# A change to a kernel

A Trainium2 kernel in raw Bass. Each change is traced through the code before it is run; then its result is given, and at the end why.

## The inputs

From the reference program:

~~~python
kernel_name = 'mk_seq_postln_d1_jaxref_r4_ce4fcf'
_drawn_inputs = setup_inputs
def setup_inputs(seed: int=0):
    np.random.seed(seed)
    _w = jnp.asarray
    def _L0_attn_setup():
        import jax, jax.numpy as jnp
        import numpy as np
        B, N, D = (2, 512, 256)
        H, FD, HD = (16, 16, 64)
        ENC = 128
        EPS = 1e-12
        RD = 4.0
        RRD = 2.0
        R2 = float(np.sqrt(2.0))
        def taylor_exp(x):
            x2 = (x[..., :, None] * x[..., None, :]).reshape(*x.shape[:-1], FD * FD) / R2
            return jnp.concatenate([jnp.ones_like(x[..., :1]), x / RRD, x2 / RD], axis=-1)
        key = jax.random.key(seed)
        ks = jax.random.split(key, 7)
        s = 1.0 / np.sqrt(D)
        x = jax.random.normal(ks[0], (B, N, D), dtype=jnp.float32)
        Wq = jax.random.normal(ks[1], (H * FD, D), dtype=jnp.float32) * s
        Wk = jax.random.normal(ks[2], (H * FD, D), dtype=jnp.float32) * s
        Wv = jax.random.normal(ks[3], (H * HD, D), dtype=jnp.float32) * s
        Wk_enc = jax.random.normal(ks[4], (H * FD, D), dtype=jnp.float32) * s
        Wv_enc = jax.random.normal(ks[5], (H * HD, D), dtype=jnp.float32) * s
        Wout = jax.random.normal(ks[6], (D, H * HD), dtype=jnp.float32) * s
        return {'x': x, 'Wq': Wq, 'Wk': Wk, 'Wv': Wv, 'Wk_enc': Wk_enc, 'Wv_enc': Wv_enc, 'Wout': Wout}
    _L0_attn_in = _L0_attn_setup()
    def _L0_ffn_setup():
        import jax, jax.numpy as jnp
        import numpy as np
        E, H, I = (8, 256, 1024)
        B, S = (4, 512)
        key = jax.random.key(seed)
        k0, k1, k2, k3 = jax.random.split(key, 4)
        s = 0.02
        return {'hidden_states': jax.random.normal(k0, (B, S, H), dtype=jnp.float32), 'w1': jax.random.normal(k1, (E, H, I), dtype=jnp.float32) * s, 'b1': jnp.zeros((E, I), dtype=jnp.float32), 'w2': jax.random.normal(k2, (E, I, H), dtype=jnp.float32) * s, 'b2': jnp.zeros((E, H), dtype=jnp.float32), 'wr': jax.random.normal(k3, (H, E), dtype=jnp.float32) * s, 'br': jnp.zeros((E,), dtype=jnp.float32)}
    _L0_ffn_in = _L0_ffn_setup()
    _d = {'L0_attn_x': _L0_attn_in['x'], 'L0_attn_Wq': _L0_attn_in['Wq'], 'L0_attn_Wk': _L0_attn_in['Wk'], 'L0_attn_Wv': _L0_attn_in['Wv'], 'L0_attn_Wk_enc': _L0_attn_in['Wk_enc'], 'L0_attn_Wv_enc': _L0_attn_in['Wv_enc'], 'L0_attn_Wout': _L0_attn_in['Wout'], 'L0_ffn_w1': _L0_ffn_in['w1'], 'L0_ffn_b1': _L0_ffn_in['b1'], 'L0_ffn_w2': _L0_ffn_in['w2'], 'L0_ffn_b2': _L0_ffn_in['b2'], 'L0_ffn_wr': _L0_ffn_in['wr'], 'L0_ffn_br': _L0_ffn_in['br']}
    _x0 = _d['L0_attn_x']
    _d['L0_attn_x'] = jax.random.normal(jax.random.fold_in(jax.random.key(seed), 1), (8, 512, 256), dtype=_x0.dtype)
    del _x0
    return _d
def setup_inputs(seed=0):
    import zlib
    import numpy as np
    out = dict(_drawn_inputs(seed))
    spreads = {'L0_ffn_b1': (0.0, 0.409), 'L0_ffn_b2': (0.0, 0.1), 'L0_ffn_br': (0.0, 0.1)}
    factors = {}
    for name, (base, spread) in spreads.items():
        noise = np.random.default_rng([zlib.crc32(name.encode()), seed]).standard_normal(out[name].shape)
        drawn = base * np.exp(spread * noise) if base else spread * noise
        out[name] = jnp.asarray(drawn.astype(out[name].dtype))
    for name, factor in factors.items():
        out[name] = (out[name] * factor).astype(out[name].dtype)
    return out
~~~

## The kernel

This version passes the check below. Parts that the changes do not touch are left out, as marked.

~~~python
from contextlib import ExitStack
import numpy as np
import concourse.bass as bass
from concourse import mybir
F32 = mybir.dt.float32
F32R = mybir.dt.float32r
BF16 = mybir.dt.bfloat16
I32 = mybir.dt.int32
ALU = mybir.AluOpType
ACT = mybir.ActivationFunctionType
AX = mybir.AxisListType
P = 128
B, N, D = 8, 512, 256
H, FD, HD = 16, 16, 64
NT = N // P
KD = D // P
PAIRS = H // 2
PM = 4
NK = N + P
E, I = 8, 1024
TOK = B * N
TT = TOK // P
IC = I // P
SLOTS = TT + E - 1
CQ = float(1.0 / (4.0 * np.sqrt(2.0)))
HALF_ROOT = float(np.sqrt(0.5))
EPS_Z, EPS_LN = 1e-12, 1e-5
SKIP = 2 * TOK
UNITS, GAPS, WIDTH = 4, 32, 1792
UNIT_BLOCKS = [[(NT, 0, 0)], [(0, 0, 0)], [(3, 384, 0), (1, 128, 128)], [(2, 256, 0)]]
UNIT_AT, UNIT_COLS = [0, 512, 1024, 1536], [512, 512, 512, 256]
FIXED, FIXES = [1, 3, 5, 7], 7
RING, ATT, INV = 4, 12, 4
V_LATE_AT = {0: 0, 2: 1, 4: 2, 5: 3, 6: 4}
QK_AT = {10: 0, 12: 1, 14: 2, 16: 3, 18: 4}
OUT_AT = {15: 0, 20: 1, 21: 2, 22: 3}
V_EARLY_AT = {23: 0, 24: 1, 25: 2, 26: 3, 27: 4}
TURN_AT, ROUTER_AT = {28: 0, 29: 1}, 30
XH_GAP, XL_GAP = 7, 8
INVERT_GAP, NORM_GAP, MOMENTS_GAP, CENTRE_GAP, RSTD_GAP = 1, 6, 24, 26, 25
COPY_UNIT, DEN_UNIT = 3, 2
QH = N // 2
def piece_numbers():
    order = []
    for b in range(B):
        for g in range(GAPS):
            if g in V_LATE_AT:
                order.append((b, "v", NT + 1 + V_LATE_AT[g]))
            if g in QK_AT and b + 1 < B:
                order.append((b + 1, "qk", QK_AT[g]))
            if g in OUT_AT and b > 0:
                order.append((b - 1, "out", OUT_AT[g]))
            if g in V_EARLY_AT and b + 1 < B:
                order.append((b + 1, "v", V_EARLY_AT[g]))
            if g in TURN_AT and b > 0:
                order.append((b - 1, "turn", TURN_AT[g]))
            if g == ROUTER_AT and b > 0:
                order.append((b - 1, "router", 0))
    order += [(B - 1, "turn", k) for k in range(2)] + [(B - 1, "router", 0)]
    return {key: n for n, key in enumerate(order)}
PIECE_NO = piece_numbers()
def attention_and_experts(nc, xT_in, x_in, wqk_in, wv_in, wo_in, w1_in, b1_in, w2_in, b2_in, wr_in, br_in, out):
    ybuf = nc.dram_tensor("attention_rows", [TOK + 1, D], F32).ap()
    inv_rows = nc.dram_tensor("inv_rows", [H, N], F32).ap()
    k_rows = nc.dram_tensor("k_rows", [2, H, 4, FD, NK], F32).ap()
    q_rows = nc.dram_tensor("q_rows", [2, H, 4, FD, N], F32).ap()
    with ExitStack() as ctx:
        def sem(name):
            return ctx.enter_context(nc.semaphore(name))
        logits = ctx.enter_context(nc.sbuf_tensor("logits", [P, TT, E], F32))
        ident = ctx.enter_context(nc.sbuf_tensor("ident", [P, P], F32))
        tables = (
            ctx.enter_context(nc.sbuf_tensor("falling", [P, E], F32)),
            ctx.enter_context(nc.sbuf_tensor("tile_starts", [P, TT], F32)),
            ctx.enter_context(nc.sbuf_tensor("count128", [P, P], F32)),
            ctx.enter_context(nc.sbuf_tensor("before", [P, P], BF16)),
            ctx.enter_context(nc.sbuf_tensor("ones", [P, P], BF16)),
            ctx.enter_context(nc.sbuf_tensor("ones32", [P, TT], F32)),
# ... lines 79 to 82 left out
def attention(nc, sem, xT_in, x_in, wqk_in, wv_in, wo_in, wr_in, br_in, ybuf, inv_rows, k_rows, q_rows,
              logits, ident, tables):
    falling, tile_starts, count128, before, ones, ones32 = tables
    with ExitStack() as ctx:
        def sb(name, shape, dt=F32):
            return ctx.enter_context(nc.sbuf_tensor(name, shape, dt))
        def ps(name, shape):
            return ctx.enter_context(nc.psum_tensor(name, shape, F32))
# ... lines 91 to 98 left out
        kh, kl = sb("kh", [P, 2, NK], F32R), sb("kl", [P, 2, NK], F32R)
        qop = sb("qop", [P, RING, N], F32R)
        kop = sb("kop", [P, RING, NK], F32R)
        values = sb("values", [P, NT + 1, I])
        w = sb("w", [P, 2, 2, WIDTH])
        wsum = sb("wsum", [P, 2, 2, N])
        att = sb("att", [P, ATT, N])
        den_sb = sb("den_sb", [P, QH])
        inv = sb("inv", [P, INV, N])
        y = sb("y", [P, NT, D])
        yT = sb("yT", [P, NT * KD, P])
        mask = sb("mask", [P, 2 * P])
        onehot = sb("onehot", [P, 63])
        of_pair = sb("of_pair", [P, PAIRS])
        of_group = sb("of_group", [P, 2, P])
        stats = sb("stats", [P, NT, 6])
        mv = sb("mv", [P, NT, 2])
        eps, minus_half = sb("y_eps", [P, 1]), sb("y_minus_half", [P, 1])
        rstd = sb("rstd", [P, NT])
        zrow = den_sb[0:1, :]
        slot = [ps("slot0", [P, 2, N]), ps("slot1", [P, 2, N])]
        osum = [ps("osum0", [P, N]), ps("osum1", [P, N])]
        den = ps("den", [P, N])
        piece = ps("piece", [P, N])
        w_loaded = [sem(f"w_loaded{i}") for i in range(7)]
        small_loaded = sem("small_loaded")
        w_split = sem("w_split")
        consts, zeroed, filled, router_made = sem("consts"), sem("zeroed"), sem("filled"), sem("router_tables")
        xT_loaded, y_loaded = sem("xT_loaded"), sem("y_loaded")
        x_split = sem("x_split")
        kq_sent = sem("kq_sent")
        op_ready = [sem(f"op_ready{i}") for i in range(RING // 2)]
        scored, squared, w_ready, wsummed = sem("scored"), sem("squared"), sem("w_ready"), sem("wsummed")
        weighed, att_copied = sem("weighed"), sem("att_copied")
        den_full, den_copied = sem("den_full"), sem("den_copied")
        inverted, inv_out = sem("inverted"), sem("inv_out")
        inv_loaded = [sem(f"inv_loaded{i}") for i in range(INV // 2)]
        normalised = sem("normalised")
        piece_full, piece_read = sem("piece_full"), sem("piece_read")
        qk_hi = sem("qk_hi")
        first_full, first_low, first_copied = sem("first_full"), sem("first_low"), sem("first_copied")
        paired, picked, spread, out_full, out_read = (sem(n) for n in ("paired", "picked", "spread", "out_full",
                                                                       "out_read"))
        y_step, rstd_step, y_ready = sem("y_step"), sem("rstd_step"), sem("y_ready")
        y_stored = sem("y_stored")
        STEPS = 2 * NT
        first_bank = [slot[0][:, 0, :], slot[0][:, 1, :], slot[1][:, 0, :], slot[1][:, 1, :], osum[0][:, :],
                      osum[1][:, :], den[:, :], piece[:, :], osum[0][:, :], osum[1][:, :]]
        spread_bank = [den, osum[0]]
        def staged(n):
            return att[:, 8 + n, :] if n < 3 else att[:, 2 * (n - 3):2 * (n - 3) + 2, :]
        def out_bank(t):
            return slot[t // 2][:, t % 2, 0:D]
        def nth(b, kind, i):
            return PIECE_NO[b, kind, i]
        block = ctx.enter_context(nc.Block())
        @block.sync
        def _(sp):
            def load_x(b):
                if b > 0:
                    sp.wait_ge(x_split, 2 * b)
                sp.dma_start(xT[:, :, :], xT_in[b]).then_inc(xT_loaded, 16)
            def load_rows(b):
                if b > 0:
                    sp.wait_ge(y_stored, 16 * b)
                    sp.wait_ge(piece_full, nth(b - 1, "turn", 1) + 1)
                sp.dma_start(y[:, :, :], x_in[b]).then_inc(y_loaded, 16)
            def send(b, m):
                if b >= 2:
                    for r in range(RING // 2):
                        sp.wait_ge(op_ready[r], 64 * (b - 1))
                heads = slice(8 * m, 8 * m + 8)
                def low_made(i):
                    if b == 0:
                        sp.wait_ge(first_low, i + 1)
                    else:
                        sp.wait_ge(piece_read, nth(b, "qk", i) + 1)
# ... lines 176 to 187 left out
            def gather(b, g):
                n = b * PAIRS // 2 + g
                sp.wait_ge(kq_sent, 128 * (2 * b + g // 2 + 1))
                if n >= RING // 2:
                    sp.wait_ge(scored, UNITS * 2 * (n - RING // 2 + 1))
                at, heads = n * 2 % RING, slice(4 * g, 4 * g + 4)
                sp.dma_start(kop[:, at:at + 2, :].bitcast(F32),
                             k_rows[b % 2, heads].rearrange("(p s) c i n -> (s c i) p n", p=2))\
                    .then_inc(op_ready[n % 2], 16)
                sp.dma_start(qop[:, at:at + 2, :].bitcast(F32),
                             q_rows[b % 2, heads].rearrange("(p s) c i n -> (s c i) p n", p=2))\
                    .then_inc(op_ready[n % 2], 16)
            def store_inverse(b):
                sp.wait_ge(inverted, b + 1)
                if b > 0:
                    for i in range(len(inv_loaded)):
                        sp.wait_ge(inv_loaded[i], 32 * b * PAIRS // (2 * len(inv_loaded)))
                for s in range(2):
                    for c in range(2):
                        at = 32 * (2 * s + c)
                        sp.dma_start(inv_rows[PAIRS * s:PAIRS * s + PAIRS, QH * c:QH * c + QH],
                                     den_sb[at:at + PAIRS, :]).then_inc(inv_out, 16)
            def load_inverse(b, g):
                n = b * PAIRS // 2 + g
                if n >= INV // 2:
                    sp.wait_ge(normalised, 2 * (n - INV // 2 + 1))
                at = 2 * n % INV
                sp.wait_ge(inv_out, 64 * (b + 1))
                for s in range(2):
                    rows = inv_rows[PAIRS * s + 2 * g:PAIRS * s + 2 * g + 2, :]
                    sp.dma_start(inv[HD * s:HD * s + HD, at:at + 2, :],
                                 rows.partition_broadcast(HD)).then_inc(inv_loaded[n % (INV // 2)], 16)
            def store_rows(b):
                sp.wait_ge(y_ready, NT * (b + 1))
                sp.dma_start(ybuf[1:TOK + 1, :].rearrange("(b t p) d -> b p t d", p=P, t=NT)[b],
                             y[:, :, :]).then_inc(y_stored, 16)
# ... lines 224 to 259 left out
        def _(pool):
            pool.memset(den_sb[:, :], 0.0).then_inc(zeroed, 1)
            pool.memset(ident[:, :], 0.0).then_inc(filled, 1)
            pool.memset(mask[:, :], 1.0).then_inc(filled, 1)
            pool.memset(onehot[:, :], 0.0).then_inc(filled, 1)
            pool.memset(eps[:, :], EPS_LN).then_inc(filled, 1)
# ... lines 266 to 268 left out
            pool.affine_select(out=ident[:, :], in_=ident[:, :], compare_op=ALU.not_equal, fill=1.0, base=0,
                               pattern=[[-1, P]], channel_multiplier=1).then_inc(consts, 1)
            pool.affine_select(out=mask[:, :].rearrange("p (b c) -> p b c", b=2),
                               in_=mask[:, :].rearrange("p (b c) -> p b c", b=2), compare_op=ALU.is_ge, fill=0.0,
                               base=0, pattern=[[0, 2], [1, P]], channel_multiplier=-1).then_inc(consts, 1)
            pool.memset(onehot[:, 31:32], 1.0).then_inc(consts, 1)
# ... lines 275 to 292 left out
            def add_blocks(n, u):
                src, dst = w[:, n % 2, :, :], wsum[:, n % 2, :, :]
                pool.wait_ge(w_ready, FIXES * n + FIXED[u])
                if u == 1:
                    if n >= 2:
                        pool.wait_ge(den_full, n - 1)
                    pool.tensor_tensor(dst, src[:, :, 0:N], src[:, :, N:2 * N], ALU.add).then_inc(wsummed, 1)
                elif u == 2:
                    pool.wait_ge(wsummed, 4 * n + 1)
                    pool.tensor_tensor(dst[:, :, P:N], dst[:, :, P:N], src[:, :, 2 * N + P:3 * N],
                                       ALU.add).then_inc(wsummed, 1)
                    pool.wait_ge(wsummed, 4 * n + 2)
                    pool.tensor_tensor(dst[:, :, 3 * P:N], dst[:, :, 3 * P:N], src[:, :, 2 * N:2 * N + P],
                                       ALU.add).then_inc(wsummed, 1)
                else:
                    pool.wait_ge(wsummed, 4 * n + 3)
                    pool.tensor_tensor(dst[:, :, 2 * P:N], dst[:, :, 2 * P:N], src[:, :, 3 * N:WIDTH],
                                       ALU.add).then_inc(wsummed, 1)
            def deviation(b):
                pool.wait_ge(y_step, STEPS * (b + 1))
                pool.tensor_tensor(rstd[:, :], mv[:, :, 1], eps[:, :].to_broadcast([P, NT]),
                                   ALU.add).then_inc(rstd_step, 1)
                pool.wait_ge(rstd_step, 2 * b + 1)
                pool.tensor_tensor(rstd[:, :], rstd[:, :], minus_half[:, :].to_broadcast([P, NT]),
                                   ALU.pow).then_inc(rstd_step, 1)
            for u in range(1, UNITS):
                add_blocks(0, u)
            for b in range(B):
                for g in range(GAPS):
                    n, u = b * PAIRS + g // UNITS + 1, g % UNITS
                    if n < B * PAIRS and u > 0:
                        add_blocks(n, u)
                    if b > 0 and g == RSTD_GAP:
                        deviation(b - 1)
            deviation(B - 1)
        @block.scalar
        def _(act):
            def square(n, u):
                at, cols = UNIT_AT[u], UNIT_COLS[u]
                act.wait_ge(scored, UNITS * n + u + 1)
                if n >= 2:
                    act.wait_ge(weighed, UNITS * (n - 2) + u + 1)
                    act.wait_ge(wsummed, 4 * (n - 1))
                act.activation(w[:, n % 2, :, at:at + cols], slot[u % 2][:, :, 0:cols], ACT.Square,
                               bias=HALF_ROOT).then_inc(squared, 1)
            def copy_first(t):
                act.wait_ge(first_full, 5 + t + 1)
                act.activation(values[:, t, 0:512], first_bank[5 + t], ACT.Copy).then_inc(first_copied, 1)
            def copy_values(b, c, t):
                act.wait_ge(piece_full, nth(b, "v", 5 * c + t) + 1)
                act.activation(values[:, t, 512 * c:512 * c + 512], piece[:, :], ACT.Copy).then_inc(piece_read, 1)
            def high_qk(b, i):
                if b == 0:
                    act.wait_ge(first_full, i + 1)
                else:
                    act.wait_ge(piece_full, nth(b, "qk", i) + 1)
                if i == 0 and b > 0:
                    act.wait_ge(kq_sent, 256 * b)
                dst = (qh[:, 0, :], kh[:, 0, 0:N], kh[:, :, N:NK], qh[:, 1, :], kh[:, 1, 0:N])[i]
                bank = first_bank[i] if b == 0 else piece[:, :]
                src = bank[:, 0:2 * P].rearrange("p (m n) -> p m n", m=2) if i == 2 else bank
                act.activation(dst, src, ACT.Copy, scale=CQ if i in (0, 3) else 1.0).then_inc(qk_hi, 1)
            def copy_att(n):
                act.wait_ge(weighed, UNITS * (n + 1))
                if n == 0:
                    act.wait_ge(w_split, 22)
                if n >= ATT:
                    act.wait_ge(piece_full, nth((n - ATT) // PAIRS, "out", NT - 1) + 1)
                act.activation(att[:, n % ATT, :], osum[n % 2][:, :], ACT.Copy).then_inc(att_copied, 1)
            def copy_den(b):
                act.wait_ge(den_full, PAIRS * (b + 1))
                if b > 0:
                    act.wait_ge(inv_out, 64 * b)
                else:
                    act.wait_ge(small_loaded, 64)
                act.activation(den_sb[:, :], den[:, 0:QH], ACT.Identity, bias=EPS_Z).then_inc(den_copied, 1)
            act.wait_ge(xT_loaded, 16)
            act.activation(xh[:, :, :], xT[:, :, :], ACT.Copy).then_inc(x_split, 1)
# ... lines 371 to 376 left out
            for b in range(B):
                for g in range(GAPS):
                    p, u = g // UNITS, g % UNITS
                    if g - 1 in V_LATE_AT:
                        copy_values(b, 1, V_LATE_AT[g - 1])
                    if b + 1 < B and g - 1 in QK_AT:
                        high_qk(b + 1, QK_AT[g - 1])
                    if b + 1 < B and g - 1 in V_EARLY_AT:
                        copy_values(b + 1, 0, V_EARLY_AT[g - 1])
                    if b * PAIRS + p + 1 < B * PAIRS:
                        square(b * PAIRS + p + 1, u)
                    if u == COPY_UNIT and b * PAIRS + p > 0:
                        copy_att(b * PAIRS + p - 1)
                copy_den(b)
            copy_att(B * PAIRS - 1)
        @block.vector
        def _(dve):
            def split_qk(n):
                hi, lo = (t[:, n, :, :].rearrange("p k n -> p (k n)") for t in (wqk_h, wqk_l))
                dve.wait_ge(w_loaded[n], 16)
                dve.tensor_copy(hi, staged(n)).then_inc(w_split, 1)
                dve.wait_ge(w_split, 2 * n + 1)
                dve.tensor_tensor(lo, staged(n), hi.bitcast(F32), ALU.subtract).then_inc(w_split, 1)
            def split_v(c, n):
                hi, lo = (t[:, n // 2, n % 2, 512 * c:512 * c + 512] for t in (wv_h, wv_l))
                src = staged(3 + n)[:, c, :]
                dve.wait_ge(w_loaded[3 + n], 16)
                dve.tensor_copy(hi, src).then_inc(w_split, 1)
                dve.wait_ge(w_split, 6 + 2 * (4 * c + n) + 1)
                dve.tensor_tensor(lo, src, hi.bitcast(F32), ALU.subtract).then_inc(w_split, 1)
            def split_x_high(b):
                dve.wait_ge(xT_loaded, 16 * (b + 1))
                dve.wait_ge(piece_full, nth(b - 1, "v", 9) + 1)
                dve.tensor_copy(xh[:, :, :], xT[:, :, :]).then_inc(x_split, 1)
            def split_x_low(b):
                dve.wait_ge(x_split, 2 * b + 1)
                dve.tensor_tensor(xl[:, :, :], xT[:, :, :], xh[:, :, :].bitcast(F32), ALU.subtract).then_inc(x_split, 1)
            def low_qk(b, i):
                dve.wait_ge(qk_hi, 5 * b + i + 1)
                hi = (qh[:, 0, :], kh[:, 0, 0:N], kh[:, :, N:NK], qh[:, 1, :], kh[:, 1, 0:N])[i]
                dst = (ql[:, 0, :], kl[:, 0, 0:N], kl[:, :, N:NK], ql[:, 1, :], kl[:, 1, 0:N])[i]
                bank = first_bank[i] if b == 0 else piece[:, :]
                src = bank[:, 0:2 * P].rearrange("p (m n) -> p m n", m=2) if i == 2 else bank
                dve.scalar_tensor_tensor(dst, src, CQ if i in (0, 3) else 1.0, hi.bitcast(F32), ALU.mult,
                                         ALU.subtract).then_inc(first_low if b == 0 else piece_read, 1)
            def finish_weights(n, u):
                src = w[:, n % 2, :, UNIT_AT[u]:UNIT_AT[u] + UNIT_COLS[u]]
                cut = (0, P, 2 * P, P)[u]
                dve.wait_ge(squared, UNITS * n + u + 1)
                if cut:
                    dve.scalar_tensor_tensor(src[:, :, 0:cut], src[:, :, 0:cut], 0.5,
                                             mask[:, 0:cut].unsqueeze(1).to_broadcast([P, 2, cut]), ALU.add,
                                             ALU.mult).then_inc(w_ready, 1)
                dve.tensor_scalar(src[:, :, cut:], src[:, :, cut:], 0.5, None, ALU.add).then_inc(w_ready, 1)
            def invert(b):
                dve.wait_ge(den_copied, b + 1)
                dve.reciprocal(den_sb[:, :], den_sb[:, :]).then_inc(inverted, 1)
            def normalise(n):
                dve.wait_ge(inv_loaded[n // 2 % (INV // 2)], 32 * (n // INV + 1))
                dve.wait_ge(att_copied, n + 1)
                dve.tensor_tensor(att[:, n % ATT, :], att[:, n % ATT, :], inv[:, n % INV, :],
                                  ALU.mult).then_inc(normalised, 1)
            def pick(p):
                if p == 0:
                    dve.wait_ge(inverted, B)
                    dve.wait_ge(paired, 1)
                dve.tensor_scalar(inv[:, p // 2, QH * (p % 2):QH * (p % 2) + QH], den_sb[:, :], of_pair[:, p:p + 1],
                                  None, ALU.mult).then_inc(picked, 1)
            def normalise_last(p):
                n = (B - 1) * PAIRS + p
                dve.wait_ge(spread, p + 1)
                dve.wait_ge(att_copied, n + 1)
                dve.tensor_tensor(att[:, n % ATT, :], att[:, n % ATT, :], spread_bank[p % 2][:, :],
                                  ALU.mult).then_inc(normalised, 1)
            def residual_last(t):
                dve.wait_ge(out_full, t + 1)
                if t == 0:
                    dve.wait_ge(y_loaded, 16 * B)
                dve.tensor_tensor(y[:, t, :], out_bank(t), y[:, t, :], ALU.add).then_inc(out_read, 1)
                dve.wait_ge(out_read, t + 1)
                dve.bn_stats(stats[:, t, :], y[:, t, :]).then_inc(y_step, 1)
            def residual(b, t):
                dve.wait_ge(piece_full, nth(b, "out", t) + 1)
                dve.wait_ge(y_loaded, 16 * (b + 1))
                dve.tensor_tensor(y[:, t, :], piece[:, 0:D], y[:, t, :], ALU.add).then_inc(piece_read, 1)
                dve.wait_ge(piece_read, nth(b, "out", t) + 1)
                dve.bn_stats(stats[:, t, :], y[:, t, :]).then_inc(y_step, 1)
            def moments(b):
                dve.wait_ge(y_step, STEPS * b + NT)
                for t in range(NT):
                    dve.bn_aggr(mv[:, t, :], stats[:, t, :]).then_inc(y_step, 1)
            def centre(b):
                dve.wait_ge(rstd_step, 2 * b + 2)
                for t in range(NT):
                    dve.tensor_scalar(y[:, t, :], y[:, t, :], mv[:, t, 0:1], rstd[:, t:t + 1], ALU.subtract,
                                      ALU.mult).then_inc(y_ready, 1)
            def copy_turned(b, k):
                dve.wait_ge(piece_full, nth(b, "turn", k) + 1)
                bank = osum[1] if b == B - 1 and k == 1 else piece
                dve.tensor_copy(yT[:, 4 * k:4 * k + 4, :],
                                bank[:, :].rearrange("p (t n) -> p t n", n=P)).then_inc(piece_read, 1)
            def logits_of(b):
                dve.wait_ge(piece_full, nth(b, "router", 0) + 1)
                dve.tensor_tensor(logits[:, bass.ts(b, NT), :], piece[:, 0:NT * E].rearrange("p (t e) -> p t e", e=E),
                                  br[:, :].unsqueeze(1).to_broadcast([P, NT, E]), ALU.add).then_inc(piece_read, 1)
            dve.wait_ge(xT_loaded, 16)
            split_x_low(0)
            for n in range(3):
                split_qk(n)
            for i in range(3):
                low_qk(0, i)
            split_v(0, 0)
            low_qk(0, 3)
            split_v(0, 1)
            low_qk(0, 4)
            split_v(0, 2)
            split_v(0, 3)
            for n in range(4):
                split_v(1, n)
            dve.wait_ge(consts, 5)
            dve.tensor_reduce(of_pair[:, :], ident[:, :].rearrange("p (g q) -> p q g", g=4)[:, 0:PAIRS, :], AX.X,
                              ALU.add).then_inc(paired, 1)
            for u in range(UNITS):
                finish_weights(0, u)
            dve.wait_ge(small_loaded, 64)
            for b in range(B):
                for g in range(GAPS):
                    n, u = b * PAIRS + g // UNITS + 1, g % UNITS
                    if b + 1 < B and g - 1 in QK_AT:
                        low_qk(b + 1, QK_AT[g - 1])
                    if b > 0 and g - 1 in OUT_AT:
                        residual(b - 1, OUT_AT[g - 1])
                    if b > 0 and g - 1 in TURN_AT:
                        copy_turned(b - 1, TURN_AT[g - 1])
                    if b > 0 and g - 1 == ROUTER_AT:
                        logits_of(b - 1)
                    if n < B * PAIRS:
                        finish_weights(n, u)
                    if b + 1 < B and g == XH_GAP:
                        split_x_high(b + 1)
                    if b + 1 < B and g == XL_GAP:
                        split_x_low(b + 1)
                    if b > 0 and g == INVERT_GAP:
                        invert(b - 1)
                    if b > 0 and 0 <= g - NORM_GAP < PAIRS:
                        normalise((b - 1) * PAIRS + g - NORM_GAP)
                    if b > 0 and g == MOMENTS_GAP:
                        moments(b - 1)
                    if b > 0 and g == CENTRE_GAP:
                        centre(b - 1)
            invert(B - 1)
            pick(0)
            pick(1)
            for p in range(PAIRS):
                if p + 2 < PAIRS:
                    pick(p + 2)
                normalise_last(p)
            for t in range(NT):
                residual_last(t)
            moments(B - 1)
            centre(B - 1)
            copy_turned(B - 1, 0)
            copy_turned(B - 1, 1)
            logits_of(B - 1)
        @block.tensor
        def _(pe):
            def three(dst, wh, wl, vh, vl):
                parts = [(wh, vh), (wh, vl), (wl, vh)]
                for n, (a, k) in enumerate((a, k) for a in range(3) for k in range(KD)):
                    last = pe.matmul(dst, parts[a][0](k), parts[a][1](k), start=(n == 0), stop=(n == 3 * KD - 1),
                                     skip_group_check=True)
                return last
            def take_piece(b, kind, i):
                if nth(b, kind, i) > 0:
                    pe.wait_ge(piece_read, nth(b, kind, i))
            def project_qk(b, i):
                which, ms, cols = ((0, (0,), N), (1, (0,), N), (2, (0, 1), P), (0, (1,), N), (1, (1,), N))[i]
                if b > 0:
                    take_piece(b, "qk", i)
                if i == 0:
                    pe.wait_ge(x_split, 2 * (b + 1))
                if b == 0:
                    pe.wait_ge(w_split, 2 * (which + 1))
                bank = first_bank[i] if b == 0 else piece[:, :]
                for n, m in enumerate(ms):
                    last = three(bank[:, n * cols:(n + 1) * cols],
                                 lambda k: wqk_h[:, which, k, m * P:m * P + P],
                                 lambda k: wqk_l[:, which, k, m * P:m * P + P],
                                 lambda k: xh[:, k, 0:cols], lambda k: xl[:, k, 0:cols])
                last.then_inc(first_full if b == 0 else piece_full, 1)
            def project_values(b, c, t):
                enc = int(t == NT)
                a, cols = 0 if enc else t * P, slice(512 * c, 512 * c + 512)
                first = b == 0 and c == 0
                if not first:
                    take_piece(b, "v", 5 * c + t)
                elif t == 3:
                    pe.wait_ge(first_low, 5)
                elif t == 4:
                    pe.wait_ge(first_copied, 1)
                if b == 0:
                    pe.wait_ge(w_split, (10, 14, 18, 22)[2 * c + enc])
                last = three(first_bank[5 + t] if first else piece[:, :], lambda k: xh[:, k, a:a + P], lambda k: xl[:, k, a:a + P],
                             lambda k: wv_h[:, enc, k, cols], lambda k: wv_l[:, enc, k, cols])
                last.then_inc(first_full if first else piece_full, 1)
            def output(b, t):
                take_piece(b, "out", t)
                if t == 0:
                    pe.wait_ge(normalised, PAIRS * (b + 1))
                    if b == 0:
                        pe.wait_ge(small_loaded, 64)
                for p in range(PAIRS):
                    last = pe.matmul(piece[:, 0:D], att[:, (b * PAIRS + p) % ATT, t * P:t * P + P], wo[:, p, :],
                                     start=(p == 0), stop=(p == PAIRS - 1))
                last.then_inc(piece_full, 1)
            def spread_inverse(p):
                pe.wait_ge(picked, p + 1)
                if p == 0:
                    pe.wait_ge(att_copied, (B - 1) * PAIRS + PAIRS - 1)
                if p >= 2:
                    pe.wait_ge(normalised, (B - 1) * PAIRS + p - 1)
                for c in range(2):
                    last = pe.matmul(spread_bank[p % 2][:, QH * c:QH * c + QH], of_group[:, c, :],
                                     inv[:, p // 2, QH * (p % 2):QH * (p % 2) + QH], start=True, stop=True)
                last.then_inc(spread, 1)
            def output_last(p):
                n = (B - 1) * PAIRS + p
                pe.wait_ge(normalised, n + 1)
                if p == 0:
                    pe.wait_ge(squared, UNITS * PAIRS * B)
                for t in range(NT):
                    last = pe.matmul(out_bank(t), att[:, n % ATT, t * P:t * P + P], wo[:, p, :], start=(p == 0),
                                     stop=(p == PAIRS - 1), skip_group_check=True)
                    if p == PAIRS - 1:
                        last.then_inc(out_full, 1)
            def turn_rows(b, k):
                bank = osum[1] if b == B - 1 and k == 1 else piece
                if bank is piece:
                    take_piece(b, "turn", k)
                else:
                    pe.wait_ge(att_copied, B * PAIRS)
                if k == 0:
                    pe.wait_ge(y_ready, NT * (b + 1))
                for n in range(4):
                    t, c = 2 * k + n // KD, n % KD
                    last = pe.transpose(bank[:, n * P:n * P + P], y[:, t, c * P:c * P + P], ident[:, :])
                last.then_inc(piece_full, 1)
            def router(b):
                take_piece(b, "router", 0)
                for t in range(NT):
                    for k in range(KD):
                        last = pe.matmul(piece[:, t * E:(t + 1) * E], yT[:, t * KD + k, :], wr[:, k, :],
                                         start=(k == 0), stop=(k == KD - 1), skip_group_check=True)
                last.then_inc(piece_full, 1)
            def scores(n, u):
                if u == 0:
                    pe.wait_ge(op_ready[n // 2 % 2], 32 * (n // RING + 1))
                if n == 0 and u < 2:
                    pe.wait_ge(first_low, 2 * u + 2)
                if UNITS * n + u >= 2:
                    pe.wait_ge(squared, UNITS * n + u - 1)
                for j, q0, col in UNIT_BLOCKS[u]:
                    for s in range(2):
                        last = pe.matmul(slot[u % 2][:, s, col:col + N - q0],
                                         kop[HD * s:HD * s + HD, n % RING, j * P:j * P + P],
                                         qop[HD * s:HD * s + HD, n % RING, q0:N], start=True, stop=True,
                                         skip_group_check=True)
                last.then_inc(scored, 1)
            def weigh(n, u):
# ... lines 646 to 649 left out
                if u == 0 and n == 0:
                    pe.wait_ge(first_copied, 5)
                elif u == 0 and p % 4 == 0:
                    pe.wait_ge(piece_read, nth(n // PAIRS, "v", 9 if p else 4) + 1)
                for j, q0, col in UNIT_BLOCKS[u]:
                    for s in range(2):
                        h, at = 2 * p + s, UNIT_AT[u] + col
                        last = pe.matmul(osum[n % 2][HD * s:HD * s + HD, q0:N], values[:, j, h * HD:h * HD + HD],
                                         w[:, n % 2, s, at:at + N - q0], start=(u == 0), stop=(u == UNITS - 1),
                                         skip_group_check=True)
                last.then_inc(weighed, 1)
            def denominators(n):
                b, p = n // PAIRS, n % PAIRS
                pe.wait_ge(wsummed, 4 * n + 4)
                if p == 0 and b > 0:
                    pe.wait_ge(den_copied, b)
                for s in range(2):
                    for c in range(2):
                        at = 32 * (2 * s + c)
                        last = pe.matmul(den[at:at + 32, 0:QH], onehot[:, 31 - p:63 - p],
                                         wsum[:, n % 2, s, QH * c:QH * c + QH], start=(p == 0),
                                         stop=(p == PAIRS - 1), tile_position=(0, at), skip_group_check=True)
                last.then_inc(den_full, 1)
# ... lines 673 to 679 left out
            for b in range(B):
                for g in range(GAPS):
# ... lines 682 to 684 left out
                    weigh(n, u)
                    if u == DEN_UNIT:
                        denominators(n)
                    if g in V_LATE_AT:
                        project_values(b, 1, V_LATE_AT[g])
                    if b + 1 < B and g in QK_AT:
                        project_qk(b + 1, QK_AT[g])
                    if b > 0 and g in OUT_AT:
                        output(b - 1, OUT_AT[g])
                    if b + 1 < B and g in V_EARLY_AT:
                        project_values(b + 1, 0, V_EARLY_AT[g])
                    if b > 0 and g in TURN_AT:
                        turn_rows(b - 1, TURN_AT[g])
                    if b > 0 and g == ROUTER_AT:
                        router(b - 1)
            spread_inverse(0)
# ... lines 701 to 707 left out
def experts(nc, sem, w1_in, b1_in, w2_in, b2_in, ybuf, logits, ident, tables, out):
    with ExitStack() as ctx:
        def sb(name, shape, dt=F32):
            return ctx.enter_context(nc.sbuf_tensor(name, shape, dt))
        def ps(name, shape):
            return ctx.enter_context(nc.psum_tensor(name, shape, F32))
# ... lines 714 to 730 left out
EVEN = SLOTS + SLOTS % 2
CODED = 8
LOADED_EARLY = 2
def load_expert(sp, e, w1, w2, w1_in, w2_in, w_sem):
    sp.dma_start(w1[:, e, :, :], w1_in[:, e, :, :]).then_inc(w_sem[e % 2], 16)
    sp.dma_start(w2[:, e, :, :], w2_in[:, e, :, :]).then_inc(w_sem[e % 2], 16)
def route(nc, ctx, sem, w_seq, table_loaded, w_sem, routed, w1, w2, b1, b2, w1_in, w2_in, b1_in, b2_in,
          logits, tables, row_index, out_index, gates, expert_of):
    falling, tile_starts, count128, before, ones, ones32 = tables
    def sb(name, shape, dt=F32):
        return ctx.enter_context(nc.sbuf_tensor(name, shape, dt))
    def ps(name, shape):
        return ctx.enter_context(nc.psum_tensor(name, shape, F32))
# ... lines 744 to 782 left out
    def _(sp):
        sp.dma_start(b1[:, :], b1_in).then_inc(table_loaded, 16)
        sp.dma_start(b2[:, :], b2_in.partition_broadcast(P)).then_inc(table_loaded, 16)
        for e in range(LOADED_EARLY):
            load_expert(sp, e, w1, w2, w1_in, w2_in, w_sem)
        sp.wait_ge(table_loaded, 32)
    @block.gpsimd
    def _(pool):
        pool.iota(token1[:, :], [[P, TT]], base=1, channel_multiplier=1,
                  allow_small_or_imprecise_dtypes=True).then_inc(made, 1)
    @block.scalar
    def _(act):
        act.wait_ge(exp_in, 1)
        act.activation(gate[:, :], second[:, :], ACT.Exp).then_inc(exp_out, 1)
    @block.tensor
    def _(pe):
        pe.wait_ge(counted, 1)
        flat = hot[:, :, :].rearrange("p t e -> p (t e)")
        pe.matmul(ranks[:, :], before[:, :], flat, start=True, stop=True)
        pe.matmul(totals[:, :], ones[:, :], flat, start=True, stop=True).then_inc(counted, 1)
        for t in range(TT):
            if t % (TT // CODED) == 0:
                pe.wait_ge(placed, t // (TT // CODED) + 1)
            last = pe.matmul(found[:, :], in_row[:, t, :], carried[:, t, :, :].rearrange("p a s -> p (a s)"),
                             start=(t == 0), stop=(t == TT - 1))
        last.then_inc(found_all, 1)
    @block.vector
    def _(dve):
        n = [0]
        def after(op):
            n[0] += 1
            op.then_inc(step, 1)
            dve.wait_ge(step, n[0])
        def over_e(ap):
            return ap.unsqueeze(2).to_broadcast([P, TT, E])
        def over_t(ap):
            return ap.unsqueeze(1).to_broadcast([P, TT, E])
        after(dve.tensor_reduce(top[:, :], logits[:, :, :], AX.X, ALU.max))
        after(dve.tensor_tensor(key[:, :, :], logits[:, :, :], over_e(top[:, :]), ALU.is_ge))
# ... lines 822 to 824 left out
        dve.sem_inc(counted, 1)
        after(dve.scalar_tensor_tensor(rest[:, :, :], hot[:, :, :], -3.0e38, logits[:, :, :], ALU.mult, ALU.add))
        after(dve.tensor_reduce(second[:, :], rest[:, :, :], AX.X, ALU.max))
        after(dve.tensor_tensor(second[:, :], second[:, :], top[:, :], ALU.subtract))
# ... lines 829 to 831 left out
        for e in range(E):
            op = dve.tensor_tensor_scan(cum[:, e, :], ones32[:, :], by_tile[:, :, e], 0.0, ALU.mult, ALU.add)
            if e < E - 1:
                n[0] += 1
                op.then_inc(step, 1)
        after(op)
        after(dve.tensor_tensor(more[:, :, :], cum[:, :, TT - 1:TT].to_broadcast([P, E, TT]),
                                tile_starts[:, :].unsqueeze(1).to_broadcast([P, E, TT]), ALU.is_gt))
        after(dve.tensor_reduce(used[:, :], more[:, :, :], AX.X, ALU.add))
        after(dve.tensor_scalar(used[:, :], used[:, :], 1.0, None, ALU.max))
        after(dve.tensor_tensor_scan(last_slot[:, :], ones32[:, 0:E], used[:, :], 0.0, ALU.mult, ALU.add))
# ... lines 843 to 884 left out
def run_experts(nc, ctx, sem, w_seq, w1, w2, b1, b2, row_index, out_index, gates, expert_of,
                ybuf, ident, out, w_sem, w1_in, w2_in):
    RING = 4
    UNROLL = 4
    PEELED = 3
    def sb(name, shape, dt=F32):
        return ctx.enter_context(nc.sbuf_tensor(name, shape, dt))
    def ps(name, shape):
        return ctx.enter_context(nc.psum_tensor(name, shape, F32))
# ... lines 894 to 920 left out
    NORM = 4
    FINAL = 4
    def steps(eng, body):
        for s in range(PEELED):
            body(s, s)
        loops = (SLOTS - PEELED - 1) // UNROLL
        with eng.Fori(0, loops) as i:
            for j in range(UNROLL):
                body(i * UNROLL + (PEELED + j), PEELED + j)
        for s in range(PEELED + loops * UNROLL, SLOTS):
            body(s, s)
    def expert(eng, s):
        return eng.value_load(expert_of[0:1, bass.ds(s, 1)], min_val=0, max_val=E - 1)
    block = ctx.enter_context(nc.Block())
    @block.sync
    def _(sp):
        for e in range(LOADED_EARLY, E):
            load_expert(sp, e, w1, w2, w1_in, w2_in, w_sem)
            sp.wait_ge(w_sem[(e - 1) % 2], 32 * ((e - 1) // 2 + 1))
            if e - 1 == LOADED_EARLY - 1:
                sp.sem_inc(w_seq, LOADED_EARLY)
            else:
                sp.sem_inc(w_seq, 1)
        sp.wait_ge(w_sem[(E - 1) % 2], 32 * ((E - 1) // 2 + 1))
        sp.sem_inc(w_seq, 1)
    @block.gpsimd
    def _(pool):
# ... lines 948 to 950 left out
        def gather(s, k):
            pool.tensor_copy(rows_col[:, k % RING:k % RING + 1], row_index[:, bass.ds(s, 1)]).then_inc(indexed, 1)
            pool.wait_ge(indexed, s + 1)
            pool.sem_inc(passed, 1)
            pool.indirect_dma_start(rows[:, k % RING, :], None, ybuf[:, :],
                                    bass.IndirectOffsetOnAxis(ap=rows_col[:, k % RING:k % RING + 1], axis=0))\
                .then_inc(gathered[k % RING], 16)
        def finish(s, k):
            p = k % 2
# ... lines 960 to 963 left out
            pool.wait_ge(norm_step, s * NORM + NORM)
            pool.tensor_tensor(rs[:, p:p + 1], mv[:, p, 1:2], eps[:, :], ALU.add).then_inc(final_step, 1)
            pool.wait_ge(final_step, s * FINAL + 2)
            pool.tensor_tensor(rs[:, p:p + 1], rs[:, p:p + 1], minus_half[:, :], ALU.pow).then_inc(final_step, 1)
# ... lines 968 to 990 left out
        def turn(s, k):
            act.wait_ge(turned_full, s + 1)
            if not (isinstance(s, int) and s < 2):
                act.wait_ge(up_full, s - 1)
            act.activation(rowsT[:, k % 2, :, :], turned[:, :].rearrange("p (k n) -> p k n", k=KD),
                           ACT.Copy).then_inc(rowsT_ready, 1)
        def body(s, k):
            if not (isinstance(s, int) and s == SLOTS - 1):
                turn(s + 1, k + 1)
            e = expert(act, s)
            act.wait_ge(upT_full, s + 1)
            if not (isinstance(s, int) and s < 2):
                act.wait_ge(down_full, s - 1)
            for c in range(IC):
                act.activation(active[:, k % 2, c, :], upT[:, c * P:(c + 1) * P], ACT.Gelu,
                               bias=b1[:, bass.ds(e * IC + c, 1)]).then_inc(active_ready, 1)
# ... lines 1007 to 1009 left out
    def _(dve):
        def residual(s, k):
            p = k % 2
            e = expert(dve, s)
            dve.wait_ge(down_full, s + 1)
            if not (isinstance(s, int) and s < 2):
                dve.wait_ge(final_step, s * FINAL - FINAL)
            dve.tensor_tensor(result[:, p, :], down[p][:, :], b2[:, bass.ds(e * D, D)], ALU.add).then_inc(down_read, 1)
            dve.wait_ge(down_read, s + 1)
            dve.scalar_tensor_tensor(result[:, p, :], result[:, p, :], gates[:, bass.ds(s, 1)], rows[:, k % RING, :],
                                     ALU.mult, ALU.add).then_inc(norm_step, 1)
            dve.wait_ge(norm_step, s * NORM + 1)
            dve.bn_stats(stats[:, p, :], result[:, p, :]).then_inc(norm_step, 1)
            dve.wait_ge(norm_step, s * NORM + 2)
            dve.sem_inc(dve_passed, 1)
            dve.bn_aggr(mv[:, p, :], stats[:, p, :]).then_inc(norm_step, 1)
            dve.wait_ge(norm_step, s * NORM + 3)
            dve.tensor_scalar(centred[:, p, :], result[:, p, :], mv[:, p, 0:1], None,
                              ALU.subtract).then_inc(norm_step, 1)
        def body(s, k):
            dve.wait_ge(up_full, s + 1)
            if not (isinstance(s, int) and s < 2):
                dve.wait_ge(upT_full, s - 1)
            dve.tensor_copy(inner[:, k % 2, :], up[:, :]).then_inc(inner_ready, 1)
            if not (isinstance(s, int) and s == 0):
                residual(s - 1, k - 1)
# ... lines 1036 to 1038 left out
    def _(pe):
        def turn(s, k):
            pe.wait_ge(gathered[k % RING], (s - k % RING) * (16 // RING) + 16)
            if not (isinstance(s, int) and s == 0):
                pe.wait_ge(rowsT_ready, s)
            for c in range(KD):
                last = pe.transpose(turned[:, c * P:(c + 1) * P], rows[:, k % RING, c * P:(c + 1) * P], ident[:, :])
            last.then_inc(turned_full, 1)
        def second(s, k):
            e = expert(pe, s)
            pe.wait_ge(active_ready, s * IC + IC)
            if not (isinstance(s, int) and s < 2):
                pe.wait_ge(down_read, s - 1)
            for c in range(IC):
                last = pe.matmul(down[k % 2][:, :], active[:, k % 2, c, :], w2[:, bass.ds(e, 1), c, :].rearrange(
                    "p o d -> p (o d)"), start=(c == 0), stop=(c == IC - 1))
            last.then_inc(down_full, 1)
# ... lines 1056 to 1080 left out
_OUT = (B, N, D)
def kernel(**inputs):
# ... lines 1083 to 1087 left out
    def by_row(w):
        return w.T.reshape(KD, P, w.shape[0]).transpose(1, 0, 2)
# ... lines 1090 to 1106 left out
    args = [nc.dram_tensor(k, v.shape, mybir.dt.from_np(v.dtype), kind="ExternalInput").ap() for k, v in arrays.items()]
    out = nc.dram_tensor("out", _OUT, F32, kind="ExternalOutput").ap()
# ... lines 1109 to 1112 left out
~~~

## The check

Each version is built for the chip and then run in the instruction-level simulator with its race detector on. The run must end, and the outputs must be finite and agree with the reference within bounds. A version can fail by a data race, a semaphore race, a deadlock, NaN or inf, wrong values, a read of memory that it has not written, or a refusal by the build. The simulator fills memory that was never written with NaN and refuses most reads of bytes that still belong to an earlier tile.

## Change 1, to the kernel above

~~~diff
--- before.py
+++ after.py
@@ -31,14 +31,14 @@
 UNIT_AT, UNIT_COLS = [0, 512, 1024, 1536], [512, 512, 512, 256]
 FIXED, FIXES = [1, 3, 5, 7], 7
 RING, ATT, INV = 4, 12, 4
-V_LATE_AT = {0: 0, 2: 1, 4: 2, 5: 3, 6: 4}
-QK_AT = {10: 0, 12: 1, 14: 2, 16: 3, 18: 4}
-OUT_AT = {15: 0, 20: 1, 21: 2, 22: 3}
-V_EARLY_AT = {23: 0, 24: 1, 25: 2, 26: 3, 27: 4}
-TURN_AT, ROUTER_AT = {28: 0, 29: 1}, 30
-XH_GAP, XL_GAP = 7, 8
-INVERT_GAP, NORM_GAP, MOMENTS_GAP, CENTRE_GAP, RSTD_GAP = 1, 6, 24, 26, 25
-COPY_UNIT, DEN_UNIT = 3, 2
+V_LATE_AT = {0: 0, 1: 1, 2: 2, 3: 3, 4: 4}
+QK_AT = {9: 0, 11: 1, 13: 2, 15: 3, 17: 4}
+OUT_AT = {18: 0, 20: 1, 22: 2, 24: 3}
+V_EARLY_AT = {19: 0, 21: 1, 23: 2, 25: 3, 27: 4}
+TURN_AT, ROUTER_AT = {29: 0, 30: 1}, 31
+XH_GAP, XL_GAP = 6, 7
+INVERT_GAP, NORM_GAP, MOMENTS_GAP, CENTRE_GAP, RSTD_GAP = 1, 8, 25, 27, 26
+COPY_UNIT, DEN_UNIT = 0, 3
 QH = N // 2
 def piece_numbers():
     order = []
@@ -136,6 +136,7 @@
         normalised = sem("normalised")
         piece_full, piece_read = sem("piece_full"), sem("piece_read")
         qk_hi = sem("qk_hi")
+        mask_in = sem("mask_in")
         first_full, first_low, first_copied = sem("first_full"), sem("first_low"), sem("first_copied")
         paired, picked, spread, out_full, out_read = (sem(n) for n in ("paired", "picked", "spread", "out_full",
                                                                        "out_read"))
@@ -143,7 +144,8 @@
         y_stored = sem("y_stored")
         STEPS = 2 * NT
         first_bank = [slot[0][:, 0, :], slot[0][:, 1, :], slot[1][:, 0, :], slot[1][:, 1, :], osum[0][:, :],
-                      osum[1][:, :], den[:, :], piece[:, :], osum[0][:, :], osum[1][:, :]]
+                      osum[1][:, :], piece[:, :], osum[0][:, :], osum[1][:, :], piece[:, :]]
+        mask_bank = den[:, QH:N]
         spread_bank = [den, osum[0]]
         def staged(n):
             return att[:, 8 + n, :] if n < 3 else att[:, 2 * (n - 3):2 * (n - 3) + 2, :]
@@ -425,7 +427,7 @@
                 dve.wait_ge(squared, UNITS * n + u + 1)
                 if cut:
                     dve.scalar_tensor_tensor(src[:, :, 0:cut], src[:, :, 0:cut], 0.5,
-                                             mask[:, 0:cut].unsqueeze(1).to_broadcast([P, 2, cut]), ALU.add,
+                                             mask_bank[:, 0:cut].unsqueeze(1).to_broadcast([P, 2, cut]), ALU.add,
                                              ALU.mult).then_inc(w_ready, 1)
                 dve.tensor_scalar(src[:, :, cut:], src[:, :, cut:], 0.5, None, ALU.add).then_inc(w_ready, 1)
             def invert(b):
@@ -496,6 +498,8 @@
             dve.wait_ge(consts, 5)
             dve.tensor_reduce(of_pair[:, :], ident[:, :].rearrange("p (g q) -> p q g", g=4)[:, 0:PAIRS, :], AX.X,
                               ALU.add).then_inc(paired, 1)
+            dve.tensor_copy(mask_bank, mask[:, :]).then_inc(mask_in, 1)
+            dve.wait_ge(mask_in, 1)
             for u in range(UNITS):
                 finish_weights(0, u)
             dve.wait_ge(small_loaded, 64)
@@ -508,8 +512,8 @@
                         residual(b - 1, OUT_AT[g - 1])
                     if b > 0 and g - 1 in TURN_AT:
                         copy_turned(b - 1, TURN_AT[g - 1])
-                    if b > 0 and g - 1 == ROUTER_AT:
-                        logits_of(b - 1)
+                    if b > 1 and g == 0:
+                        logits_of(b - 2)
                     if n < B * PAIRS:
                         finish_weights(n, u)
                     if b + 1 < B and g == XH_GAP:
@@ -524,6 +528,7 @@
                         moments(b - 1)
                     if b > 0 and g == CENTRE_GAP:
                         centre(b - 1)
+            logits_of(B - 2)
             invert(B - 1)
             pick(0)
             pick(1)
@@ -570,10 +575,10 @@
                 first = b == 0 and c == 0
                 if not first:
                     take_piece(b, "v", 5 * c + t)
-                elif t == 3:
+                elif t == 2:
                     pe.wait_ge(first_low, 5)
-                elif t == 4:
-                    pe.wait_ge(first_copied, 1)
+                elif t > 2:
+                    pe.wait_ge(first_copied, t - 2)
                 if b == 0:
                     pe.wait_ge(w_split, (10, 14, 18, 22)[2 * c + enc])
                 last = three(first_bank[5 + t] if first else piece[:, :], lambda k: xh[:, k, a:a + P], lambda k: xl[:, k, a:a + P],
~~~

### Trace

1. The diff, hunk by hunk.
- Schedule tables: V_LATE 0..4, QK 9/11/13/15/17, OUT 18/20/22/24, V_EARLY 19/21/23/25/27, TURN 29/30, ROUTER 31. XH/XL become 6/7, NORM 8, MOMENTS 25, RSTD 26, CENTRE 27, COPY_UNIT 3 to 0, DEN_UNIT 2 to 3. They touch `piece`, `piece_full`, `piece_read`, `att`, `den` and `weighed`.
- New semaphore `mask_in`.
- `first_bank[6..9]` becomes piece, osum0, osum1, piece. `mask_bank = den[:, QH:N]` is new.
- `finish_weights` reads the mask from `mask_bank`.
- DVE copies `mask` into `mask_bank` and waits.
- `logits_of(b-2)` runs at g=0 of block b, and `logits_of(B-2)` after the loop.
- `project_values` waits for the first five value pieces are renumbered.

2. First banks. For t=0..4 the banks are osum1, piece, osum0, osum1, piece. t=2 reuses osum0 after q/k piece 4, closed by `first_low` 5. t=3 reuses osum1 from t=0 and waits `first_copied` 1. t=4 reuses piece from t=1 and waits `first_copied` 2. The next writer of `piece` is number 0, (0,"v",5), with no `take_piece` wait. PE issues it after `weigh(0,0)`, which waits `first_copied` 5. Closed.

3. Mask copy. The source is the pool's mask, and DVE has already waited `consts` 5. The copy is fp32, 256 columns, 1 KiB at the upper half of the 2 KiB den bank, and `mask_in` 1 orders the following reads. `src` is in SBUF, so there is one PSUM input, which the Trainium skill's PSUM page allows on VectorE. The cuts 128/256/128 fit in 256 columns. Does `denominators` with start at p==0 destroy the mask? That page says only written-bits are cleared and unwritten bytes keep their data. The final `spread_bank[0] = den` overwrites the mask only after `picked` 1, which DVE raises after every `finish_weights`. The values survive.

4. Sharing of the bank. PE writes `den[at:at+32, 0:QH]` in `denominators(n)` after `wsummed` 4n+4. DVE reads `mask_bank` in `finish_weights(n+1,u)` after `squared`, and in n+2 likewise. Nothing printed makes the DVE read for pair n+1 wait for `denominators(n)`, or PE wait for the later pair's `w_ready`. At b=0, g=3, `denominators(0)` can run beside a read of pair 1. The bytes are disjoint, but the bank and all four quadrants are shared. The PSUM page calls two engines in one bank × quadrant at once a collision, whatever the columns. It is a real hazard, dependent on overlap in time. ACT's `copy_den` beside a mask read is the same case.

5. Deferred logits. Router(b-1) is at g=31 of block b, and its read is at g=0 of block b+1. For b=2..7 the loop reads 0..5, then `logits_of(6)`, then 7 at the end. Every router piece is read once. Piece (b,"v",5) at g=0 takes `piece_read` through the router's number. DVE reads at its g=0 before `finish_weights`, so it does not depend on that piece. Closed.

6. Piece order. In a middle block the order is v-late 0..4, qk 9..17, out0 18, v0 19, out1 20, v1 21, out2 22, v2 23, out3 24, v3 25, v4 27, turns 29/30, router 31. No gap holds two kinds, so PE order matches `piece_numbers()`. Each read sits one gap later, except the router's. The numbers agree.

7. Splits and norms. `split_x_high` at g=6 waits for v piece 9, issued by PE at g=4; `split_x_low` is at 7; the first q/k use is at 9. Normalise runs at g=8..15, before out at 18. Residual 3 runs at DVE g=25, before `moments` in the same trip; `deviation` is at 26, `centre` at 27, turns at 29. These orders hold.

8. Copy of `att`, COPY_UNIT 0. ACT calls `copy_att(b*PAIRS + p - 1)` at g=4p. It waits `weighed` UNITS*(n+1), raised by PE at the last unit of the previous pair, so the osum source is in order. The ring has 12 slots. Which call first has n >= ATT? n=12 needs b*8+p=13, so b=1, p=5, g=20. It waits `piece_full` >= nth(0,"out",3)+1. PE issues output(0,3) in block 1 at g=24. Does PE reach g=24 with ACT held at g=20?

9. ACT at g=20 of block 1 has done `copy_values(2, 0, 0)` (g-1=19), `square(14,0)`, and now stands in `copy_att(12)`. PE goes on: g=20 output(0,1), read by DVE; g=21 project_values(2,0,1). The reader of that piece is `copy_values(2, 0, 1)`, called by ACT only at g=22. At g=22 PE enters output(0,2), whose `take_piece` needs `piece_read` to include (2,"v",1). ACT cannot reach that increment. DVE never reads v pieces, so no other increment can fill the count, because each piece raises `piece_read` once, in strict order. PE therefore stops at g=22 at the latest, output(0,3) is never issued, and ACT's wait is never met.

10. Does the old schedule confirm the reading? There n=12 was copied at g=23 (unit 3), while output(0,3) sat at g=22 and followed output(0,2) at 21, before v pieces at 23. At g=23 ACT had no unread v piece standing before out3. The wait was satisfiable; now the copy comes three gaps earlier and out3 two gaps later, with v1 and v2 in between.

11. Left-out lines: the scores call in PE's loop and the top of `weigh` are not printed. The cycle in step 9 needs neither: it uses only `copy_att`, `copy_values`, `take_piece` and the two tables. An extra wait there could only stop PE sooner.

12. Weighing. Two faults stand. The den bank is shared by PE writes and DVE mask reads with no order, possible from block 0 on but dependent on overlap and on disjoint bytes being judged by bank. The cycle of ACT `copy_att(12)` against PE output(0,2) in block 1 is certain on every schedule. The forecast is that the run does not end: deadlock, with a reported bank conflict as the main alternative.

Verdict before the run: it deadlocks (chance of passing: 3 in 100).

### Result

The version failed with a data race.

~~~text
PsumBankConflict: PSUM bank conflict (core 0): DVE READ(den) and the earlier PE WRITE(den) both use PSUM bank 6, partitions 0-31, and nothing orders them: the earlier instruction is PE instruction #115 and engine DVE is only synchronized with PE instructions through #88.
Prior Instruction I-4369 :  PE Matmult wait:S[wsummed]>=4 out=[dt.float32@den_set:[[512, 32], [1, 256]]] in=[dt.float32@wsum_set:[[2048, 128], [1, 256]], dt.float32@onehot_set+31:[[63, 128], [1, 32]]] start_tensor_calc=True stop_tensor_calc=False tile_size=(128, 32) tile_position=(0, 0) 
Current Instruction I-2919 : DVE TensorScalarPtr wait:S[squared]>=6 out=[dt.float32@w_set+4096:[[7168, 128], [1792, 2], [1, 128]]] in=[dt.float32@w_set+4096:[[7168, 128], [1792, 2], [1, 128]], 0.5, dt.float32@den_set+256:[[512, 128], [0, 2], [1, 128]]] op0=AluOpType.add reverse0=False op1=AluOpType.mult reverse1=False apply_transpose=False is_tensor_scalar_addr=False is_scalar_tensor_tensor=True is_tensor_tensor_scan=False negate_second_output=False  update:S[w_ready]++1
~~~

## Trying a fix

Step 4: `wsummed` >= 4 is `denominators(0)`, `squared` >= 6 is `finish_weights(1, 1)`; PE #115 lies past DVE's #88. All eight banks are allocated, so only SBUF spares `mask` the sharing, `copy_den` included. With `ATT` at 12 and `COPY_UNIT` at 0, step 9's cycle needs `output(b - 1, 3)` by gap 21.

~~~diff
--- before.py
+++ after.py
@@ -34,5 +34,5 @@
 V_LATE_AT = {0: 0, 1: 1, 2: 2, 3: 3, 4: 4}
 QK_AT = {9: 0, 11: 1, 13: 2, 15: 3, 17: 4}
-OUT_AT = {18: 0, 20: 1, 22: 2, 24: 3}
+OUT_AT = {16: 0, 18: 1, 20: 2, 21: 3}
 V_EARLY_AT = {19: 0, 21: 1, 23: 2, 25: 3, 27: 4}
 TURN_AT, ROUTER_AT = {29: 0, 30: 1}, 31
@@ -137,5 +137,4 @@
         piece_full, piece_read = sem("piece_full"), sem("piece_read")
         qk_hi = sem("qk_hi")
-        mask_in = sem("mask_in")
         first_full, first_low, first_copied = sem("first_full"), sem("first_low"), sem("first_copied")
         paired, picked, spread, out_full, out_read = (sem(n) for n in ("paired", "picked", "spread", "out_full",
@@ -146,5 +145,4 @@
         first_bank = [slot[0][:, 0, :], slot[0][:, 1, :], slot[1][:, 0, :], slot[1][:, 1, :], osum[0][:, :],
                       osum[1][:, :], piece[:, :], osum[0][:, :], osum[1][:, :], piece[:, :]]
-        mask_bank = den[:, QH:N]
         spread_bank = [den, osum[0]]
         def staged(n):
@@ -428,5 +426,5 @@
                 if cut:
                     dve.scalar_tensor_tensor(src[:, :, 0:cut], src[:, :, 0:cut], 0.5,
-                                             mask_bank[:, 0:cut].unsqueeze(1).to_broadcast([P, 2, cut]), ALU.add,
+                                             mask[:, 0:cut].unsqueeze(1).to_broadcast([P, 2, cut]), ALU.add,
                                              ALU.mult).then_inc(w_ready, 1)
                 dve.tensor_scalar(src[:, :, cut:], src[:, :, cut:], 0.5, None, ALU.add).then_inc(w_ready, 1)
@@ -499,6 +497,4 @@
             dve.tensor_reduce(of_pair[:, :], ident[:, :].rearrange("p (g q) -> p q g", g=4)[:, 0:PAIRS, :], AX.X,
                               ALU.add).then_inc(paired, 1)
-            dve.tensor_copy(mask_bank, mask[:, :]).then_inc(mask_in, 1)
-            dve.wait_ge(mask_in, 1)
             for u in range(UNITS):
                 finish_weights(0, u)
~~~

No mask read touches `den` any more. While ACT waits in `copy_att(12)` at gap 20, value piece 0 is already copied, DVE reads output 2 at the start of gap 21, and PE can issue output 3 before value piece 1. Normalising ends at gap 15, before output 0 at 16; in gap 21 `piece_numbers()` and PE both put output first. The unprinted SP order and `weigh` waits remain the risk, so a pass is likely rather than certain. Chance of passing: 83 in 100.

The patched version passed the check.

The pass confirms that the mask reads were the reported fault. It does not prove the new `OUT_AT` alone, since the cycle itself was never run, and the patched version was not run on a chip. The patch cures the race but gives up the mask's place in PSUM. "needs `output(b - 1, 3)` by gap 21" holds only beside `V_EARLY_AT` as printed: with value piece 1 later and output 2 still at gap 20, gap 22 would serve too, as far as the printed lines show.

## Why change 1 failed

The deciding rule is bank × quadrant rather than address; it is in the Trainium skill's PSUM page, and the check applies it. In the original kernel the SBUF mask kept DVE out of `den` here. A chip would be harmed when the two overlap in time: the page gives `PSUM_COLLISION` and wrong read data even for disjoint columns. That overlap on a chip is not run.

The trace in hindsight. Step 12 went wrong. Step 4 had the reported pair, yet step 12 called it "dependent on overlap" and put the cycle first as "certain on every schedule". It assumed that the detector needs overlap in time. The test is "nothing orders them", which the missing wait already met. The place also decides: the pair stands in block 0 and `copy_att(12)` in block 1, so the race is met first.

The recount supports the cycle of steps 8 and 9, but no run shows it, as the race stopped the version earlier.

To carry over. When data moves into unused columns of a PSUM bank, check every other engine's access to that bank and quadrant for an order by waits, direct or through another engine. Of two faults found, rank first the one the program reaches first, since a missing order counts for the race detector without overlap in time.
